# Reordered edge-loop schedule on the PE and Vector engines, and block-number loads without the runtime bounds check

A Trainium2 kernel in raw Bass, reviewed for correctness before it was run.

## The reference

~~~python
import numpy as np
import jax
import jax.numpy as jnp
def _softmax(x, axis=-1):
    return jax.nn.softmax(x, axis=axis)
def _gelu(x):
    return jax.nn.gelu(x, approximate=True)
def _silu(x):
    return jax.nn.silu(x)
def _sigmoid(x):
    return jax.nn.sigmoid(x)
def _layernorm(x, axis=-1, eps=1e-05):
    m = jnp.mean(x, axis=axis, keepdims=True)
    v = jnp.var(x, axis=axis, keepdims=True)
    return (x - m) / jnp.sqrt(v + eps)
def _scatter_add(tgt, idx, src, axis=0):
    return tgt.at[idx].add(src)
def _segment_sum(src, seg, n):
    return jax.ops.segment_sum(src, seg, n)
kernel_name = 'mk_gnn_preln_d1_gnn_r32_bf7e59'
def setup_inputs(seed: int=0):
    np.random.seed(seed)
    _w = jnp.asarray
    def _rec_inputs():
        import jax
        import jax.numpy as jnp
        _gk = jax.random.key(seed)
        x = -0.000202 + 1 * jax.random.normal(jax.random.fold_in(_gk, 1), (3125, 128), jnp.float32)
        _s = jax.random.randint(jax.random.fold_in(_gk, 2), (50000,), 0, 3125, jnp.int32)
        _d = jax.random.randint(jax.random.fold_in(_gk, 3), (50000,), 0, 3125, jnp.int32)
        _loop = jnp.arange(3125, dtype=jnp.int32)
        src = jnp.concatenate([_s, _d, _loop])
        dst = jnp.concatenate([_d, _s, _loop])
        _o = jnp.argsort(dst, stable=True)
        src = src[_o]
        dst = dst[_o]
        return (x, src, dst)
    x, src, dst = _rec_inputs()
    def _L0_gnn_setup():
        import jax, jax.numpy as jnp
        import numpy as np
        N, E, D, H, L, FF = (50000, 15625, 128, 8, 2, 512)
        HD = D // H
        def _layernorm(x, g, b):
            mu = jnp.mean(x, axis=-1, keepdims=True)
            var = jnp.mean(jnp.square(x - mu), axis=-1, keepdims=True)
            return (x - mu) * jax.lax.rsqrt(var + 1e-05) * g + b
        def _forward(edge_index, x, Wq, bq, Wk, bk, Wv, bv, Wo, bo, Wpos, bpos, Wdeg, bdeg, ln1_g, ln1_b, ln2_g, ln2_b, W1, b1, W2, b2):
            n = x.shape[0]
            loops = jnp.arange(n, dtype=edge_index.dtype)
            src = jnp.concatenate([edge_index[0], loops])
            dst = jnp.concatenate([edge_index[1], loops])
            scale = np.float32(np.sqrt(HD))
            for l in range(L):
                xn = _layernorm(x, ln1_g[l], ln1_b[l])
                deg = jax.ops.segment_sum(jnp.ones_like(src, dtype=x.dtype), src, num_segments=n)
                deg = (deg - deg.mean()) / (jnp.std(deg, ddof=1) + 1e-06)
                pos = xn @ Wpos[l] + bpos[l] + deg[:, None] * Wdeg[l][0] + bdeg[l]
                xp = xn + pos
                q = (xp @ Wq[l] + bq[l]).reshape(n, H, HD)
                k = (xp @ Wk[l] + bk[l]).reshape(n, H, HD)
                v = (xp @ Wv[l] + bv[l]).reshape(n, H, HD)
                att = jnp.einsum('ehd,ehd->eh', q[dst], k[src]) / scale
                att = jnp.nan_to_num(jnp.clip(att, -50.0, 50.0), nan=0.0, posinf=50.0, neginf=-50.0)
                m = jax.ops.segment_max(att, dst, num_segments=n)
                ex = jnp.exp(att - m[dst])
                s = jax.ops.segment_sum(ex, dst, num_segments=n)
                alpha = ex / (s[dst] + 1e-16)
                msg = (v[src] * alpha[:, :, None]).reshape(-1, D)
                aggr = jax.ops.segment_sum(msg, dst, num_segments=n)
                x = x + (aggr @ Wo[l] + bo[l])
                h = jax.nn.gelu(_layernorm(x, ln2_g[l], ln2_b[l]) @ W1[l] + b1[l], approximate=False)
                x = x + (h @ W2[l] + b2[l])
            return x
        key = jax.random.key(seed)
        ks = jax.random.split(key, 16)
        inp = {'x': jax.random.normal(ks[0], (N, D), jnp.float32), 'edge_index': jax.random.randint(ks[1], (2, E), 0, N, jnp.int32)}
        def w(k, shape, fan_in):
            return jax.random.normal(k, shape, jnp.float32) / np.float32(np.sqrt(fan_in))
        inp['Wq'] = w(ks[2], (L, D, D), D)
        inp['Wk'] = w(ks[3], (L, D, D), D)
        inp['Wv'] = w(ks[4], (L, D, D), D)
        inp['Wo'] = w(ks[5], (L, D, D), D)
        inp['Wpos'] = w(ks[6], (L, D, D), D)
        inp['Wdeg'] = w(ks[7], (L, 1, D), 1)
        inp['W1'] = w(ks[8], (L, D, FF), D)
        inp['W2'] = w(ks[9], (L, FF, D), FF)
        for name, shape in [('bq', (L, D)), ('bk', (L, D)), ('bv', (L, D)), ('bo', (L, D)), ('bpos', (L, D)), ('bdeg', (L, D)), ('ln1_b', (L, D)), ('ln2_b', (L, D)), ('b1', (L, FF)), ('b2', (L, D))]:
            inp[name] = jnp.zeros(shape, jnp.float32)
        inp['ln1_g'] = jnp.ones((L, D), jnp.float32)
        inp['ln2_g'] = jnp.ones((L, D), jnp.float32)
        return inp
    _L0_gnn_all = _L0_gnn_setup()
    _L0_gnn_in = {k: v for k, v in _L0_gnn_all.items() if k in ('Wq', 'bq', 'Wk', 'bk', 'Wv', 'bv', 'Wo', 'bo', 'Wpos', 'bpos', 'Wdeg', 'bdeg', 'ln1_g', 'ln1_b', 'ln2_g', 'ln2_b', 'W1', 'b1', 'W2', 'b2')}
    del _L0_gnn_all
    return {'x': x, 'src': src, 'dst': dst, 'L0_gnn_Wq': _L0_gnn_in['Wq'], 'L0_gnn_bq': _L0_gnn_in['bq'], 'L0_gnn_Wk': _L0_gnn_in['Wk'], 'L0_gnn_bk': _L0_gnn_in['bk'], 'L0_gnn_Wv': _L0_gnn_in['Wv'], 'L0_gnn_bv': _L0_gnn_in['bv'], 'L0_gnn_Wo': _L0_gnn_in['Wo'], 'L0_gnn_bo': _L0_gnn_in['bo'], 'L0_gnn_Wpos': _L0_gnn_in['Wpos'], 'L0_gnn_bpos': _L0_gnn_in['bpos'], 'L0_gnn_Wdeg': _L0_gnn_in['Wdeg'], 'L0_gnn_bdeg': _L0_gnn_in['bdeg'], 'L0_gnn_ln1_g': _L0_gnn_in['ln1_g'], 'L0_gnn_ln1_b': _L0_gnn_in['ln1_b'], 'L0_gnn_ln2_g': _L0_gnn_in['ln2_g'], 'L0_gnn_ln2_b': _L0_gnn_in['ln2_b'], 'L0_gnn_W1': _L0_gnn_in['W1'], 'L0_gnn_b1': _L0_gnn_in['b1'], 'L0_gnn_W2': _L0_gnn_in['W2'], 'L0_gnn_b2': _L0_gnn_in['b2']}
def reference(x, src, dst, L0_gnn_Wq, L0_gnn_bq, L0_gnn_Wk, L0_gnn_bk, L0_gnn_Wv, L0_gnn_bv, L0_gnn_Wo, L0_gnn_bo, L0_gnn_Wpos, L0_gnn_bpos, L0_gnn_Wdeg, L0_gnn_bdeg, L0_gnn_ln1_g, L0_gnn_ln1_b, L0_gnn_ln2_g, L0_gnn_ln2_b, L0_gnn_W1, L0_gnn_b1, L0_gnn_W2, L0_gnn_b2):
    import jax
    import jax.numpy as jnp
    def _L0_gnn_ref(x, edge_index, Wq, bq, Wk, bk, Wv, bv, Wo, bo, Wpos, bpos, Wdeg, bdeg, ln1_g, ln1_b, ln2_g, ln2_b, W1, b1, W2, b2):
        import jax, jax.numpy as jnp
        import numpy as np
        N, E, D, H, L, FF = (50000, 15625, 128, 8, 2, 512)
        HD = D // H
        def _layernorm(x, g, b):
            mu = jnp.mean(x, axis=-1, keepdims=True)
            var = jnp.mean(jnp.square(x - mu), axis=-1, keepdims=True)
            return (x - mu) * jax.lax.rsqrt(var + 1e-05) * g + b
        def _forward(edge_index, x, Wq, bq, Wk, bk, Wv, bv, Wo, bo, Wpos, bpos, Wdeg, bdeg, ln1_g, ln1_b, ln2_g, ln2_b, W1, b1, W2, b2):
            n = x.shape[0]
            loops = jnp.arange(n, dtype=edge_index.dtype)
            src = jnp.concatenate([edge_index[0], loops])
            dst = jnp.concatenate([edge_index[1], loops])
            scale = np.float32(np.sqrt(HD))
            for l in range(L):
                xn = _layernorm(x, ln1_g[l], ln1_b[l])
                deg = jax.ops.segment_sum(jnp.ones_like(src, dtype=x.dtype), src, num_segments=n)
                deg = (deg - deg.mean()) / (jnp.std(deg, ddof=1) + 1e-06)
                pos = xn @ Wpos[l] + bpos[l] + deg[:, None] * Wdeg[l][0] + bdeg[l]
                xp = xn + pos
                q = (xp @ Wq[l] + bq[l]).reshape(n, H, HD)
                k = (xp @ Wk[l] + bk[l]).reshape(n, H, HD)
                v = (xp @ Wv[l] + bv[l]).reshape(n, H, HD)
                att = jnp.einsum('ehd,ehd->eh', q[dst], k[src]) / scale
                att = jnp.nan_to_num(jnp.clip(att, -50.0, 50.0), nan=0.0, posinf=50.0, neginf=-50.0)
                m = jax.ops.segment_max(att, dst, num_segments=n)
                ex = jnp.exp(att - m[dst])
                s = jax.ops.segment_sum(ex, dst, num_segments=n)
                alpha = ex / (s[dst] + 1e-16)
                msg = (v[src] * alpha[:, :, None]).reshape(-1, D)
                aggr = jax.ops.segment_sum(msg, dst, num_segments=n)
                x = x + (aggr @ Wo[l] + bo[l])
                h = jax.nn.gelu(_layernorm(x, ln2_g[l], ln2_b[l]) @ W1[l] + b1[l], approximate=False)
                x = x + (h @ W2[l] + b2[l])
            return x
        return _forward(edge_index, x, Wq, bq, Wk, bk, Wv, bv, Wo, bo, Wpos, bpos, Wdeg, bdeg, ln1_g, ln1_b, ln2_g, ln2_b, W1, b1, W2, b2)
    edge_index = jnp.stack([src, dst])
    h = jnp.maximum(_layernorm(x, axis=-1), 0.0)
    x = x + _L0_gnn_ref(h, edge_index, L0_gnn_Wq, L0_gnn_bq, L0_gnn_Wk, L0_gnn_bk, L0_gnn_Wv, L0_gnn_bv, L0_gnn_Wo, L0_gnn_bo, L0_gnn_Wpos, L0_gnn_bpos, L0_gnn_Wdeg, L0_gnn_bdeg, L0_gnn_ln1_g, L0_gnn_ln1_b, L0_gnn_ln2_g, L0_gnn_ln2_b, L0_gnn_W1, L0_gnn_b1, L0_gnn_W2, L0_gnn_b2)
    return x
_drawn_inputs = setup_inputs
def setup_inputs(seed=0):
    import zlib
    import numpy as np
    out = dict(_drawn_inputs(seed))
    spreads = {'L0_gnn_bq': (0.0, 0.1),
     'L0_gnn_bk': (0.0, 0.1),
     'L0_gnn_bv': (0.0, 0.1),
     'L0_gnn_bo': (0.0, 0.1),
     'L0_gnn_bpos': (0.0, 0.1),
     'L0_gnn_bdeg': (0.0, 0.1),
     'L0_gnn_ln1_g': (1.0, 0.2),
     'L0_gnn_ln1_b': (0.0, 0.1),
     'L0_gnn_ln2_g': (1.0, 0.2),
     'L0_gnn_ln2_b': (0.0, 0.1),
     'L0_gnn_b1': (0.0, 0.1),
     'L0_gnn_b2': (0.0, 0.1)}
    factors = {}
    for name, (base, spread) in spreads.items():
        noise = np.random.default_rng([zlib.crc32(name.encode()), seed]).standard_normal(out[name].shape)
        drawn = base * np.exp(spread * noise) if base else spread * noise
        out[name] = jnp.asarray(drawn.astype(out[name].dtype))
    for name, factor in factors.items():
        out[name] = (out[name] * factor).astype(out[name].dtype)
    return out
~~~

## The kernel before

This version passed the check below.

~~~python
from contextlib import ExitStack
import numpy as np
import concourse.bass as bass
from concourse import mybir
F32 = mybir.dt.float32
BF16 = mybir.dt.bfloat16
I32 = mybir.dt.int32
U32 = mybir.dt.uint32
U8 = mybir.dt.uint8
ALU = mybir.AluOpType
ACT = mybir.ActivationFunctionType
AX = mybir.AxisListType.X
ENG = mybir.EngineType
P = 128
N, D, H, L, FF = 3125, 128, 8, 2, 512
HD = D // H
E = 103125
BLOCKS = -(-N // P)
NP = BLOCKS * P
TAIL = N - (BLOCKS - 1) * P
TILES = -(-E // P)
G = 4
RING = 4
STEPS = TILES - 1 + BLOCKS
ROUNDS = -(-STEPS // (G * RING))
GROUPS = ROUNDS * RING
STEPS_P = GROUPS * G
TILES_P = STEPS_P - (BLOCKS - 1)
SC = -(-(STEPS_P + G * RING) // P)
TC = -(-TILES_P // P)
FC = FF // P
CONSTS = 14
KV = 2 * D
AGG = D + H
CB = 4
CHUNKS = [(c * CB, min(CB, BLOCKS - c * CB)) for c in range(-(-BLOCKS // CB))]
NCH = len(CHUNKS)
HT = 8
HSTEPS = TILES_P // HT
W_POS, W_QKV, W_O, W_1, W_2 = 0, D, 4 * D, 5 * D, 5 * D + FF
W_COLS = W_2 + FC * D
V_G1, V_B1, V_G2, V_B2, V_POS, V_DEG, V_FF = range(W_COLS, W_COLS + 7)
W_ALL = V_FF + FC
R_QKV, R_O, R_2 = 0, 3 * D, 4 * D
R_ALL = 5 * D
def given(g, low, high=GROUPS * L * G):
    return not isinstance(g, int) or low <= g < high
def build(nc, x_in, src_tiles, dst_tiles, dst_last, weights, rows, wdeg_in, out):
    with ExitStack() as ctx:
        def sb(name, shape, dt=F32):
            return ctx.enter_context(nc.sbuf_tensor(name, shape, dt))
        def sem(name):
            return ctx.enter_context(nc.semaphore(name))
        bank = [ctx.enter_context(nc.psum_tensor(f"bank{i}", [P, 512], F32)) for i in range(8)]
        kv_table = [nc.dram_tensor(f"kv_table{l}", [NP, KV], F32, kind="Internal").ap() for l in range(L)]
        block_dram = nc.dram_tensor("block_dram", [SC * P], I32, kind="Internal").ap()
        deg_dram = nc.dram_tensor("deg_dram", [NP], F32, kind="Internal").ap()
        iota_free = sb("iota_free", [P, P])
        iota_bf = sb("iota_bf", [P, P], BF16)
        ones = sb("ones", [P, P])
        ident = sb("ident", [P, P])
        ident_bf = sb("ident_bf", [P, P], BF16)
        eps = sb("eps", [P, 1])
        zeros = sb("zeros", [P, BLOCKS * H])
        valid = sb("valid", [P, BLOCKS])
        w = [sb(f"w{l}", [P, W_ALL]) for l in range(L)]
        row = [sb(f"row{l}", [P, R_ALL]) for l in range(L)]
        wdeg = sb("wdeg", [1, L, D])
        pos_bias = sb("pos_bias", [P, L])
        x0 = sb("x0", [P, BLOCKS, D])
        x = sb("x", [P, BLOCKS, D])
        xn = sb("xn", [P, BLOCKS, D])
        xnT = sb("xnT", [P, NP])
        qkv = sb("qkv", [P, BLOCKS, 3 * D])
        qp = sb("qp", [P, BLOCKS, 3, D], BF16)
        qres = sb("qres", [P, 2, CB, D])
        agg = sb("agg", [P, BLOCKS, AGG])
        stats = sb("stats", [P, BLOCKS, 6])
        mv = sb("mv", [P, BLOCKS, 2])
        std = sb("std", [P, BLOCKS])
        rstd = sb("rstd", [P, BLOCKS])
        loop_att = sb("loop_att", [P, BLOCKS * H])
        loop_nan = sb("loop_nan", [P, BLOCKS * H], U8)
        rsum = sb("rsum", [P, BLOCKS, H])
        degrow = sb("degrow", [1, NP])
        rel = sb("rel", [P, SC * P])
        srcidx = sb("srcidx", [P, SC * P], U32)
        blockrow = sb("blockrow", [1, SC * P], I32)
        idx = sb("idx", [P, RING, G], U32)
        kvr = sb("kvr", [P, RING, G, KV])
        onehot = sb("onehot", [P, RING, G, P])
        onehotT = sb("onehotT", [P, 2, G, P], BF16)
        prod = sb("prod", [P, G, D])
        att = sb("att", [P, 2, G * H])
        attc = sb("attc", [P, 2, G * H])
        attnan = sb("attnan", [P, 2, G * H], U8)
        msg = sb("msg", [P, 2, G, AGG])
        last_i = sb("last_i", [P, TC], I32)
        last_f = sb("last_f", [P, TC])
        thr = sb("thr", [P, BLOCKS - 1])
        blockno = sb("blockno", [P, BLOCKS - 1])
        before = sb("before", [P, BLOCKS - 1, TC])
        count = sb("count", [P, BLOCKS - 1])
        first = sb("first", [P, BLOCKS - 1])
        stepno = sb("stepno", [P, SC])
        begun = sb("begun", [P, SC, BLOCKS - 1])
        block = sb("block", [P, SC])
        block128 = sb("block128", [P, SC])
        tileno = sb("tileno", [P, SC], U32)
        blockT = sb("blockT", [SC, P], I32)
        deg = sb("deg", [P, BLOCKS])
        degsq = sb("degsq", [P, BLOCKS])
        degsum = sb("degsum", [P, 1])
        degstd = sb("degstd", [P, 1])
        degT = sb("degT", [BLOCKS, P])
        hT = qkv[:].rearrange("p b c -> p (b c)")[:, 0:2 * FC * 512].rearrange("p (u f n) -> p u f n", u=2, f=FC)
        src_nat = xnT[:, 0:TILES_P].bitcast(I32)
        part_i = xnT[:, TILES_P:2 * TILES_P].bitcast(I32)
        lo = xnT[:, 2 * TILES_P:3 * TILES_P]
        step_dst = kvr[:].rearrange("p r g c -> p (r g c)")[:, 0:SC * P].bitcast(I32)
        step_src = kvr[:].rearrange("p r g c -> p (r g c)")[:, SC * P:2 * SC * P].bitcast(I32)
        xn_flat = xn[:].rearrange("p b c -> p (b c)")
        step_dst_f = xn_flat[:, 0:SC * P]
        step_src_f = xn_flat[:, SC * P:2 * SC * P]
        hi = xn_flat[:, 2 * SC * P:2 * SC * P + TILES_P // 2].bitcast(BF16)
        agg_bf = agg[:].rearrange("p b c -> p (b c)").bitcast(BF16)
        oh_lo = agg_bf[:, 0:2 * HT * P].rearrange("p (u j n) -> p u j n", u=2, j=HT)
        oh_hi = agg_bf[:, 2 * HT * P:2 * HT * (P + BLOCKS)].rearrange("p (u j n) -> p u j n", u=2, j=HT)
        s_x = sem("s_x")
        s_last = sem("s_last")
        s_src = sem("s_src")
        s_w = sem("s_w")
        s_const = sem("s_const")
        s_chain = sem("s_chain")
        s_count = sem("s_count")
        s_first_ps = sem("s_first_ps")
        s_block = sem("s_block")
        s_blockT_ps = sem("s_blockT_ps")
        s_blockT = sem("s_blockT")
        s_blockrow = sem("s_blockrow")
        s_tileno = sem("s_tileno")
        s_rows = sem("s_rows")
        s_rows_f = sem("s_rows_f")
        s_rowsT_ps = sem("s_rowsT_ps")
        s_rowsT = sem("s_rowsT")
        s_digits = sem("s_digits")
        s_hist_oh = sem("s_hist_oh")
        s_hist_mm = sem("s_hist_mm")
        s_degsum = sem("s_degsum")
        s_degsum_ps = sem("s_degsum_ps")
        s_degstd = sem("s_degstd")
        s_deg = sem("s_deg")
        s_degT_ps = sem("s_degT_ps")
        s_degT = sem("s_degT")
        s_degrow = sem("s_degrow")
        s_stats = sem("s_stats")
        s_var = sem("s_var")
        s_std = sem("s_std")
        s_rstd = sem("s_rstd")
        s_xn = sem("s_xn")
        s_tp = sem("s_tp")
        s_xnT = sem("s_xnT")
        s_xp_ps = sem("s_xp_ps")
        s_xpT = sem("s_xpT")
        s_qkv_ps = sem("s_qkv_ps")
        s_qkv = sem("s_qkv")
        s_q1 = sem("s_q1")
        s_r1 = sem("s_r1")
        s_q2 = sem("s_q2")
        s_q3 = sem("s_q3")
        s_table = sem("s_table")
        s_loop_att = sem("s_loop_att")
        s_loop_ex = sem("s_loop_ex")
        s_agg0 = sem("s_agg0")
        s_rsum = sem("s_rsum")
        s_norm = sem("s_norm")
        s_o_ps = sem("s_o_ps")
        s_o = sem("s_o")
        s_ff1 = sem("s_ff1")
        s_gelu = sem("s_gelu")
        s_y_ps = sem("s_y_ps")
        s_y = sem("s_y")
        s_bias = sem("s_bias")
        s_final = sem("s_final")
        s_out = sem("s_out")
        s_idx = [sem(f"s_idx{r}") for r in range(RING)]
        s_kv = [sem(f"s_kv{r}") for r in range(RING)]
        s_seen = sem("s_seen")
        s_oh = sem("s_oh")
        s_ohT_ps = sem("s_ohT_ps")
        s_ohT = sem("s_ohT")
        s_qe = sem("s_qe")
        s_prod = sem("s_prod")
        s_att = sem("s_att")
        s_clip = sem("s_clip")
        s_attc = sem("s_attc")
        s_ex = sem("s_ex")
        s_msg = sem("s_msg")
        s_agg_ps = sem("s_agg_ps")
        s_agg = sem("s_agg")
        def chunk_cols(c):
            b0, nb = CHUNKS[c]
            return slice(b0 * P, (b0 + nb) * P)
        def chunk_bank(i, c):
            return bank[i][:, 0:CHUNKS[c][1] * D].rearrange("p (b c) -> p b c", c=D)
        def chunk_blocks(t, c):
            b0, nb = CHUNKS[c]
            return t[:, b0:b0 + nb, :]
        def tp_no(l, phase, c):
            return (l * 3 + phase) * NCH + c
        def xn_no(n, c):
            return n * BLOCKS + CHUNKS[c][0] + CHUNKS[c][1]
        def agg_bank(r, j):
            return bank[4 + 2 * (r % 2) + j // 2][:, j % 2 * AGG:(j % 2 + 1) * AGG]
        def read_blocks(engine, g):
            return nc.values_load_multi_w_load_instructions(blockrow[0:1, bass.ds(g * G, G)], engines=(engine,), min_val=0, max_val=BLOCKS - 1)[1]
        program = ctx.enter_context(nc.Block())
        @program.sync
        def _(sp):
            sp.dma_start(last_i[:], dst_last).then_inc(s_last, 16)
            sp.dma_start(src_nat, src_tiles.rearrange("t e -> (t e)").rearrange("(p t) -> p t", p=P)).then_inc(s_src, 16)
            sp.dma_start(x0[:], x_in.rearrange("(b p) c -> p b c", p=P)).then_inc(s_x, 16)
            for l in range(L):
                sp.dma_start(w[l][:], weights[l]).then_inc(s_w, 16)
                sp.dma_start(row[l][:], rows[l:l + 1, :].broadcast_to([P, R_ALL])).then_inc(s_w, 16)
            sp.dma_start(wdeg[:], wdeg_in).then_inc(s_w, 16)
            sp.wait_ge(s_blockT, 1)
            sp.dma_start(block_dram.rearrange("(c i) -> c i", i=P), blockT[:]).then_inc(s_blockrow, 16)
            sp.wait_ge(s_blockrow, 16)
            sp.dma_start(blockrow[:], block_dram.rearrange("(a i) -> a i", a=1)).then_inc(s_blockrow, 16)
            sp.wait_ge(s_degT, 1)
            sp.dma_start(deg_dram.rearrange("(b i) -> b i", i=P), degT[:]).then_inc(s_degrow, 16)
            sp.wait_ge(s_degrow, 16)
            sp.dma_start(degrow[:], deg_dram.rearrange("(a i) -> a i", a=1)).then_inc(s_degrow, 16)
            for l in range(L):
                table = kv_table[l].rearrange("(b p) c -> p b c", p=P)
                for c, (b0, nb) in enumerate(CHUNKS):
                    sp.wait_ge(s_qkv, l * BLOCKS + b0 + nb)
                    sp.dma_start(table[:, b0:b0 + nb, :], qkv[:, b0:b0 + nb, D:3 * D]).then_inc(s_table, 16)
            for c, (b0, nb) in enumerate(CHUNKS):
                sp.wait_ge(s_final, c + 1)
                if b0 + nb < BLOCKS:
                    sp.dma_start(out[b0 * P:(b0 + nb) * P, :].rearrange("(b p) c -> p b c", p=P), x0[:, b0:b0 + nb, :]).then_inc(s_out, 16)
                else:
                    sp.dma_start(out[b0 * P:N, :], x0[0:TAIL, b0, :]).then_inc(s_out, 16)
            sp.wait_ge(s_out, 16 * NCH)
        @program.gpsimd
        def _(pool):
            def iota(t, pattern, base, per_partition=0):
                pool.iota(t[:], pattern, base=base, channel_multiplier=per_partition, allow_small_or_imprecise_dtypes=True).then_inc(s_const, 1)
            iota(thr, [[P, BLOCKS - 1]], P)
            iota(blockno, [[1, BLOCKS - 1]], 1)
            iota(stepno, [[P, SC]], 0, 1)
            iota(iota_free, [[1, P]], 0)
            iota(iota_bf, [[1, P]], 0)
            for t, value in ((ones, 1.0), (ident, 0.0), (ident_bf, 0.0), (valid, 1.0), (eps, 1e-5), (zeros, 0.0)):
                pool.memset(t[:], value).then_inc(s_const, 1)
            pool.wait_ge(s_const, 11)
            pool.affine_select(out=ident[:], in_=ident[:], compare_op=ALU.not_equal, fill=1.0, base=0, pattern=[[-1, P]], channel_multiplier=1).then_inc(s_const, 1)
            pool.affine_select(out=ident_bf[:], in_=ident_bf[:], compare_op=ALU.not_equal, fill=1.0, base=0, pattern=[[-1, P]], channel_multiplier=1).then_inc(s_const, 1)
            pool.affine_select(out=valid[:], in_=valid[:], compare_op=ALU.is_ge, fill=0.0, base=N - 1, pattern=[[-P, BLOCKS]], channel_multiplier=-1).then_inc(s_const, 1)
            pool.wait_ge(s_tileno, 1)
            for rows_of, tiles in ((step_dst, dst_tiles), (step_src, src_tiles)):
                for c in range(SC):
                    pool.indirect_dma_start(rows_of[:, c * P:(c + 1) * P], None, tiles, bass.IndirectOffsetOnAxis(ap=tileno[:, c:c + 1], axis=0)).then_inc(s_rows, 16)
            for l in range(L):
                pool.wait_ge(s_table, 16 * NCH * (l + 1))
                with pool.Fori(0, ROUNDS) as it:
                    for r in range(RING):
                        pool.wait_ge(s_idx[r], it + (l * ROUNDS + 1))
                        pool.sem_inc(s_seen, 1)
                        for j in range(G):
                            pool.indirect_dma_start(kvr[:, r, j, :], None, kv_table[l], bass.IndirectOffsetOnAxis(ap=idx[:, r, j:j + 1], axis=0)).then_inc(s_kv[r], 16)
        @program.tensor
        def _(pe):
            pe.wait_ge(s_const, CONSTS)
            pe.wait_ge(s_count, 1)
            pe.matmul(bank[0][:, 0:BLOCKS - 1], ones[:], count[:], start=True, stop=True).then_inc(s_first_ps, 1)
            pe.wait_ge(s_block, 1)
            pe.transpose(bank[1][0:SC, 0:P], block[:], ident[:]).then_inc(s_blockT_ps, 1)
            def hist_step(k, buf, start=False, stop=False):
                pe.wait_ge(s_hist_oh, k + 1)
                for j in range(HT):
                    mm = pe.matmul(bank[2][:, 0:BLOCKS], oh_lo[:, buf, j, :], oh_hi[:, buf, j, :], start=start and j == 0, stop=stop and j == HT - 1)
                mm.then_inc(s_hist_mm, 1)
            hist_step(0, 0, start=True)
            with pe.Fori(0, HSTEPS // 2 - 1) as i:
                hist_step(2 * i + 1, 1)
                hist_step(2 * i + 2, 0)
            for k in range(2 * (HSTEPS // 2) - 1, HSTEPS):
                hist_step(k, k % 2, stop=k == HSTEPS - 1)
            pe.wait_ge(s_degsum, 1)
            pe.matmul(bank[0][:, 0:1], ones[:], degsum[:], start=True, stop=True).then_inc(s_degsum_ps, 1)
            pe.wait_ge(s_deg, 1)
            pe.transpose(bank[1][0:BLOCKS, 0:P], deg[:], ident[:]).then_inc(s_degT_ps, 1)
            for k in range(2 * SC):
                pe.wait_ge(s_rows_f, k + 1)
                if k >= 2:
                    pe.wait_ge(s_rowsT, k - 1)
                rows_f = step_dst_f if k < SC else step_src_f
                pe.transpose(bank[3 + k % 2][:, 0:P], rows_f[:, k % SC * P:(k % SC + 1) * P], ident[:]).then_inc(s_rowsT_ps, 1)
            def turn(l, phase, c, n=None):
                if n is None:
                    pe.wait_ge(s_norm, l * NCH + c + 1)
                else:
                    pe.wait_ge(s_xn, xn_no(n, c))
                t = tp_no(l, phase, c)
                if t >= 2:
                    pe.wait_ge(s_xnT, t - 1)
                b0, nb = CHUNKS[c]
                for b in range(nb):
                    mm = pe.transpose(bank[t % 2][:, b * P:(b + 1) * P], xn[:, b0 + b, :], ident[:])
                mm.then_inc(s_tp, 1)
            def pos(l, c):
                pe.wait_ge(s_xnT, tp_no(l, 0, c) + 1)
                if c >= 2:
                    pe.wait_ge(s_xpT, l * NCH + c - 1)
                o = bank[2 + c % 2][:, 0:CHUNKS[c][1] * P]
                pe.matmul(o, w[l][:, W_POS:W_POS + D], xnT[:, chunk_cols(c)], start=True, stop=False)
                pe.matmul(o, wdeg[0:1, l, :], degrow[0:1, chunk_cols(c)], start=False, stop=True).then_inc(s_xp_ps, 1)
            def project(l, c):
                pe.wait_ge(s_xpT, l * NCH + c + 1)
                b0, nb = CHUNKS[c]
                for b in range(b0, b0 + nb):
                    if b >= 4:
                        pe.wait_ge(s_qkv, l * BLOCKS + b - 3)
                    pe.matmul(bank[4 + b % 4][:, 0:3 * D], xnT[:, b * P:(b + 1) * P], w[l][:, W_QKV:W_QKV + 3 * D], start=True, stop=True).then_inc(s_qkv_ps, 1)
            def edge_turn(l, g, r):
                n = l * GROUPS + g
                pe.wait_ge(s_oh, n + 1)
                view = onehot[:, r, :, :].bitcast(BF16).rearrange("p j (n two) -> p j n two", two=2)
                for j in range(G):
                    mm = pe.transpose(bank[r % 2][:].bitcast(BF16)[:, j * P:(j + 1) * P], view[:, j, :, 1], ident_bf[:])
                mm.then_inc(s_ohT_ps, 1)
            def edge_q(l, g, r):
                n = l * GROUPS + g
                blocks = read_blocks(ENG.PE, g)
                pe.wait_ge(s_ohT, n + 1)
                for j in range(G):
                    for part in range(3):
                        mm = pe.matmul(bank[2 + r % 2][:, j * D:(j + 1) * D], onehotT[:, r % 2, j, :],
                                       qp[:, bass.ds(blocks[j], 1), part, :].rearrange("p a c -> p (a c)"), start=part == 0, stop=part == 2)
                mm.then_inc(s_qe, 1)
            def edge_sum(l, g, r):
                n = l * GROUPS + g
                pe.wait_ge(s_msg, n + 1)
                for j in range(G):
                    mm = pe.matmul(agg_bank(r, j), onehot[:, r, j, :], msg[:, r % 2, j, :], start=True, stop=True)
                mm.then_inc(s_agg_ps, 1)
            def edge_iteration(l, g, r):
                if given(g, 0, GROUPS - 2):
                    edge_turn(l, g + 2, (r + 2) % RING)
                if given(g, 0, GROUPS - 1):
                    edge_q(l, g + 1, (r + 1) % RING)
                if given(g, 1):
                    edge_sum(l, g - 1, (r - 1) % RING)
            def attention_out(l, c):
                pe.wait_ge(s_xnT, tp_no(l, 1, c) + 1)
                if c >= 2:
                    pe.wait_ge(s_o, l * NCH + c - 1)
                b0, nb = CHUNKS[c]
                for b in range(nb):
                    mm = pe.matmul(bank[2 + c % 2][:, b * D:(b + 1) * D], xnT[:, (b0 + b) * P:(b0 + b + 1) * P], w[l][:, W_O:W_O + D], start=True, stop=True)
                mm.then_inc(s_o_ps, 1)
            def hidden(l, c):
                pe.wait_ge(s_xnT, tp_no(l, 2, c) + 1)
                for f in range(FC):
                    if c >= 1:
                        pe.wait_ge(s_gelu, (l * NCH + c - 1) * FC + f + 1)
                    pe.matmul(bank[4 + f][:, 0:CHUNKS[c][1] * P], w[l][:, W_1 + f * P:W_1 + (f + 1) * P], xnT[:, chunk_cols(c)], start=True, stop=True).then_inc(s_ff1, 1)
            def ff_out(l, c):
                pe.wait_ge(s_gelu, (l * NCH + c + 1) * FC)
                if c >= 2:
                    pe.wait_ge(s_y, l * NCH + c - 1)
                for b in range(CHUNKS[c][1]):
                    for f in range(FC):
                        mm = pe.matmul(bank[2 + c % 2][:, b * D:(b + 1) * D], hT[:, c % 2, f, b * P:(b + 1) * P], w[l][:, W_2 + f * D:W_2 + (f + 1) * D], start=f == 0, stop=f == FC - 1)
                mm.then_inc(s_y_ps, 1)
            pe.wait_ge(s_w, 16 * (2 * L + 1))
            pe.wait_ge(s_degrow, 32)
            pe.wait_ge(s_blockrow, 32)
            for l in range(L):
                turn(l, 0, 0, n=2 * l + 1)
                for c in range(NCH):
                    if c + 1 < NCH:
                        turn(l, 0, c + 1, n=2 * l + 1)
                    pos(l, c)
                    if c >= 1:
                        project(l, c - 1)
                project(l, NCH - 1)
                pe.wait_ge(s_q3, (l + 1) * NCH)
                edge_turn(l, 0, 0)
                edge_turn(l, 1, 1)
                edge_q(l, 0, 0)
                for g in range(RING):
                    edge_iteration(l, g, g)
                with pe.Fori(1, ROUNDS - 1) as it:
                    for r in range(RING):
                        edge_iteration(l, it * RING + r, r)
                for r in range(RING):
                    edge_iteration(l, GROUPS - RING + r, r)
                edge_sum(l, GROUPS - 1, RING - 1)
                turn(l, 1, 0)
                for c in range(NCH):
                    if c + 1 < NCH:
                        turn(l, 1, c + 1)
                    attention_out(l, c)
                turn(l, 2, 0, n=2 * l + 2)
                for c in range(NCH):
                    if c + 1 < NCH:
                        turn(l, 2, c + 1, n=2 * l + 2)
                    hidden(l, c)
                    if c >= 1:
                        ff_out(l, c - 1)
                ff_out(l, NCH - 1)
        @program.scalar
        def _(act):
            def root_var(n):
                act.wait_ge(s_var, (n + 1) * BLOCKS)
                act.activation(std[:], mv[:, :, 1], ACT.Sqrt, bias=eps[:]).then_inc(s_std, 1)
            act.wait_ge(s_const, CONSTS)
            act.wait_ge(s_degsum_ps, 1)
            act.activation(degstd[:], bank[0][:, 0:1], ACT.Sqrt, scale=1.0 / (N - 1)).then_inc(s_degstd, 1)
            root_var(0)
            def untranspose(l, phase, c, gain=None, shift=None):
                t = tp_no(l, phase, c)
                act.wait_ge(s_tp, t + 1)
                source = bank[t % 2][:, 0:CHUNKS[c][1] * P]
                if gain is None:
                    act.copy(xnT[:, chunk_cols(c)], source).then_inc(s_xnT, 1)
                else:
                    act.activation(xnT[:, chunk_cols(c)], source, ACT.Identity, bias=w[l][:, shift:shift + 1], scale=w[l][:, gain:gain + 1]).then_inc(s_xnT, 1)
            def q_first(l, c):
                act.wait_ge(s_qkv, l * BLOCKS + CHUNKS[c][0] + CHUNKS[c][1])
                act.copy(chunk_blocks(qp[:, :, 0, :], c), chunk_blocks(qkv[:, :, 0:D], c)).then_inc(s_q1, 1)
            def q_second(l, c):
                act.wait_ge(s_r1, l * NCH + c + 1)
                act.copy(chunk_blocks(qp[:, :, 1, :], c), qres[:, c % 2, 0:CHUNKS[c][1], :]).then_inc(s_q2, 1)
            def edge_copy(l, g, r):
                n = l * GROUPS + g
                act.wait_ge(s_ohT_ps, n + 1)
                act.copy(onehotT[:, r % 2, :, :].rearrange("p j e -> p (j e)"), bank[r % 2][:].bitcast(BF16)[:, 0:G * P]).then_inc(s_ohT, 1)
            def edge_exp(l, g, r):
                n = l * GROUPS + g
                act.wait_ge(s_attc, n + 1)
                act.activation(msg[:, r % 2, :, D:AGG], attc[:, r % 2, :].rearrange("p (j h) -> p j h", h=H), ACT.Exp).then_inc(s_ex, 1)
            def edge_iteration(l, g, r):
                edge_exp(l, g, r)
                if given(g, 0, GROUPS - 2):
                    edge_copy(l, g + 2, (r + 2) % RING)
            def gelu(l, c):
                for f in range(FC):
                    act.wait_ge(s_ff1, (l * NCH + c) * FC + f + 1)
                    if c >= 2:
                        act.wait_ge(s_y_ps, l * NCH + c - 1)
                    n = CHUNKS[c][1] * P
                    act.activation(hT[:, c % 2, f, 0:n], bank[4 + f][:, 0:n], ACT.Gelu, bias=w[l][:, V_FF + f:V_FF + f + 1]).then_inc(s_gelu, 1)
            act.wait_ge(s_w, 16 * (2 * L + 1))
            for l in range(L):
                root_var(2 * l + 1)
                untranspose(l, 0, 0, V_G1, V_B1)
                for c in range(NCH + 2):
                    if c + 1 < NCH:
                        untranspose(l, 0, c + 1, V_G1, V_B1)
                    if 0 <= c - 1 < NCH:
                        q_first(l, c - 1)
                    if 0 <= c - 2:
                        q_second(l, c - 2)
                act.wait_ge(s_loop_att, l + 1)
                act.activation(agg[:, :, D:AGG], loop_att[:].rearrange("p (b h) -> p b h", h=H), ACT.Exp).then_inc(s_loop_ex, 1)
                edge_copy(l, 0, 0)
                edge_copy(l, 1, 1)
                for g in range(RING):
                    edge_iteration(l, g, g)
                with act.Fori(1, ROUNDS - 1) as it:
                    for r in range(RING):
                        edge_iteration(l, it * RING + r, r)
                for r in range(RING):
                    edge_iteration(l, GROUPS - RING + r, r)
                for c in range(NCH):
                    untranspose(l, 1, c)
                root_var(2 * l + 2)
                untranspose(l, 2, 0, V_G2, V_B2)
                for c in range(NCH):
                    if c + 1 < NCH:
                        untranspose(l, 2, c + 1, V_G2, V_B2)
                    gelu(l, c)
        @program.vector
        def _(dve):
            links = [0]
            def link(instruction):
                links[0] += 1
                instruction.then_inc(s_chain, 1)
                dve.wait_ge(s_chain, links[0])
            dve.wait_ge(s_last, 16)
            link(dve.tensor_copy(last_f[:], last_i[:]))
            dve.wait_ge(s_const, CONSTS)
            link(dve.tensor_tensor(before[:], last_f[:].unsqueeze(1).broadcast_to([P, BLOCKS - 1, TC]), thr[:].unsqueeze(2).broadcast_to([P, BLOCKS - 1, TC]), ALU.is_lt))
            dve.tensor_reduce(count[:], before[:], AX, ALU.add).then_inc(s_count, 1)
            dve.wait_ge(s_first_ps, 1)
            link(dve.tensor_tensor(first[:], bank[0][:, 0:BLOCKS - 1], blockno[:], ALU.add))
            link(dve.tensor_tensor(begun[:], first[:].unsqueeze(1).broadcast_to([P, SC, BLOCKS - 1]), stepno[:].unsqueeze(2).broadcast_to([P, SC, BLOCKS - 1]), ALU.is_le))
            dve.tensor_reduce(block[:], begun[:], AX, ALU.add).then_inc(s_block, 1)
            dve.wait_ge(s_block, 1)
            link(dve.tensor_tensor(stepno[:], stepno[:], block[:], ALU.subtract))
            dve.tensor_scalar(tileno[:], stepno[:], float(TILES_P - 1), None, ALU.min).then_inc(s_tileno, 1)
            link(dve.tensor_scalar(block128[:], block[:], float(P), None, ALU.mult))
            dve.wait_ge(s_blockT_ps, 1)
            dve.tensor_copy(blockT[:], bank[1][0:SC, 0:P]).then_inc(s_blockT, 1)
            dve.wait_ge(s_src, 16)
            link(dve.tensor_scalar(part_i, src_nat, P - 1, None, ALU.bitwise_and))
            link(dve.tensor_copy(lo, part_i))
            link(dve.tensor_scalar(part_i, src_nat, 7, None, ALU.logical_shift_right))
            dve.tensor_copy(hi, part_i).then_inc(s_digits, 1)
            dve.wait_ge(s_digits, 1)
            def hist_step(k, buf, t0):
                if not isinstance(k, int) or k >= 2:
                    dve.wait_ge(s_hist_mm, k - 1)
                dve.tensor_tensor(oh_hi[:, buf, :, :], iota_bf[:, 0:BLOCKS].unsqueeze(1).broadcast_to([P, HT, BLOCKS]),
                                  hi[:, bass.ds(t0, HT)].unsqueeze(2).broadcast_to([P, HT, BLOCKS]), ALU.is_equal)
                for j in range(HT):
                    ins = dve.tensor_scalar(oh_lo[:, buf, j, :], iota_bf[:], lo[:, bass.ds(t0 + j, 1)], None, ALU.is_equal)
                ins.then_inc(s_hist_oh, 1)
            hist_step(0, 0, 0)
            hist_step(1, 1, HT)
            with dve.Fori(1, HSTEPS // 2) as i:
                hist_step(2 * i, 0, 2 * i * HT)
                hist_step(2 * i + 1, 1, (2 * i + 1) * HT)
            if HSTEPS % 2:
                hist_step(HSTEPS - 1, 0, (HSTEPS - 1) * HT)
            dve.wait_ge(s_hist_mm, HSTEPS)
            link(dve.tensor_scalar(deg[:], bank[2][:, 0:BLOCKS], 1.0 - (E + N) / N, None, ALU.add))
            link(dve.tensor_tensor(deg[:], deg[:], valid[:], ALU.mult))
            link(dve.tensor_tensor(degsq[:], deg[:], deg[:], ALU.mult))
            dve.tensor_reduce(degsum[:], degsq[:], AX, ALU.add).then_inc(s_degsum, 1)
            dve.wait_ge(s_degstd, 1)
            link(dve.tensor_scalar(degstd[:], degstd[:], 1e-6, None, ALU.add))
            link(dve.reciprocal(degstd[:], degstd[:]))
            dve.tensor_scalar(deg[:], deg[:], degstd[:], None, ALU.mult).then_inc(s_deg, 1)
            dve.wait_ge(s_degT_ps, 1)
            dve.tensor_copy(degT[:], bank[1][0:BLOCKS, 0:P]).then_inc(s_degT, 1)
            dve.wait_ge(s_rows, 16 * 2 * SC)
            for c in range(SC):
                dve.tensor_scalar(step_dst_f[:, c * P:(c + 1) * P], step_dst[:, c * P:(c + 1) * P], block128[:, c:c + 1], None, ALU.subtract).then_inc(s_rows_f, 1)
            for c in range(SC):
                dve.tensor_copy(step_src_f[:, c * P:(c + 1) * P], step_src[:, c * P:(c + 1) * P]).then_inc(s_rows_f, 1)
            for k in range(2 * SC):
                dve.wait_ge(s_rowsT_ps, k + 1)
                dve.tensor_copy((rel if k < SC else srcidx)[:, k % SC * P:(k % SC + 1) * P], bank[3 + k % 2][:, 0:P]).then_inc(s_rowsT, 1)
            dve.wait_ge(s_rowsT, 2 * SC)
            link(dve.tensor_copy(rel[:, STEPS_P:STEPS_P + G * RING], rel[:, 0:G * RING]))
            link(dve.tensor_copy(srcidx[:, STEPS_P:STEPS_P + G * RING], srcidx[:, 0:G * RING]))
            def norm_stats(n, c, source):
                b0, nb = CHUNKS[c]
                for b in range(b0, b0 + nb):
                    dve.bn_stats(stats[:, b, :], source[:, b, :]).then_inc(s_stats, 1)
                dve.wait_ge(s_stats, n * BLOCKS + b0 + nb)
                for b in range(b0, b0 + nb):
                    dve.bn_aggr(mv[:, b, :], stats[:, b, :]).then_inc(s_var, 1)
            def normalise(n, target, source):
                dve.wait_ge(s_std, n + 1)
                dve.reciprocal(rstd[:], std[:]).then_inc(s_rstd, 1)
                dve.wait_ge(s_rstd, n + 1)
                for b in range(BLOCKS):
                    dve.tensor_scalar(target[:, b, :], source[:, b, :], mv[:, b, 0:1], rstd[:, b:b + 1], ALU.subtract, ALU.mult).then_inc(s_xn, 1)
            dve.wait_ge(s_x, 16)
            for c in range(NCH):
                norm_stats(0, c, x0)
            normalise(0, x, x0)
            dve.wait_ge(s_xn, BLOCKS)
            link(dve.tensor_scalar(x[:], x[:], 0.0, None, ALU.max))
            for c in range(NCH):
                norm_stats(1, c, x)
            dve.wait_ge(s_w, 16 * (2 * L + 1))
            for l in range(L):
                link(dve.tensor_tensor(pos_bias[:, l:l + 1], w[l][:, V_POS:V_POS + 1], w[l][:, V_DEG:V_DEG + 1], ALU.add))
                link(dve.tensor_scalar(w[l][:, W_QKV:W_QKV + D], w[l][:, W_QKV:W_QKV + D], HD ** -0.5, None, ALU.mult))
                link(dve.tensor_scalar(row[l][:, R_QKV:R_QKV + D], row[l][:, R_QKV:R_QKV + D], HD ** -0.5, None, ALU.mult))
            def position(l, c):
                dve.wait_ge(s_xp_ps, l * NCH + c + 1)
                cols = chunk_cols(c)
                dve.scalar_tensor_tensor(out=xnT[:, cols], in0=bank[2 + c % 2][:, 0:CHUNKS[c][1] * P], scalar=pos_bias[:, l:l + 1],
                                         in1=xnT[:, cols], op0=ALU.add, op1=ALU.add).then_inc(s_xpT, 1)
            def qkv_bias(l, c):
                b0, nb = CHUNKS[c]
                for b in range(b0, b0 + nb):
                    dve.wait_ge(s_qkv_ps, l * BLOCKS + b + 1)
                    dve.tensor_tensor(qkv[:, b, :], bank[4 + b % 4][:, 0:3 * D], row[l][:, R_QKV:R_QKV + 3 * D], ALU.add).then_inc(s_qkv, 1)
            def q_rest(l, c):
                dve.wait_ge(s_q1, l * NCH + c + 1)
                if l or c >= 2:
                    dve.wait_ge(s_q3, l * NCH + c - 1)
                dve.tensor_tensor(qres[:, c % 2, 0:CHUNKS[c][1], :], chunk_blocks(qkv[:, :, 0:D], c), chunk_blocks(qp[:, :, 0, :], c), ALU.subtract).then_inc(s_r1, 1)
            def q_third(l, c):
                dve.wait_ge(s_q2, l * NCH + c + 1)
                dve.tensor_tensor(chunk_blocks(qp[:, :, 2, :], c), qres[:, c % 2, 0:CHUNKS[c][1], :], chunk_blocks(qp[:, :, 1, :], c), ALU.subtract).then_inc(s_q3, 1)
            def by_head(t):
                return t.rearrange("p b (h d) -> p b h d", d=HD)
            def self_loops(l):
                dve.wait_ge(s_qkv, (l + 1) * BLOCKS)
                link(dve.tensor_tensor(xn[:], qkv[:, :, 0:D], qkv[:, :, D:2 * D], ALU.mult))
                link(dve.tensor_reduce(loop_att[:], xn[:].rearrange("p b (h d) -> p (b h) d", d=HD), AX, ALU.add))
                link(dve.tensor_tensor(loop_nan[:], loop_att[:], loop_att[:], ALU.not_equal))
                link(dve.tensor_scalar(loop_att[:], loop_att[:], -50.0, 50.0, ALU.max, ALU.min))
                dve.copy_predicated(loop_att[:], loop_nan[:], zeros[:]).then_inc(s_loop_att, 1)
                dve.tensor_tensor(x[:], x[:], row[l][:, R_O:R_O + D].unsqueeze(1).broadcast_to([P, BLOCKS, D]), ALU.add).then_inc(s_bias, 1)
                dve.wait_ge(s_loop_ex, l + 1)
                dve.tensor_tensor(by_head(agg[:, :, 0:D]), by_head(qkv[:, :, 2 * D:3 * D]),
                                  agg[:, :, D:AGG].unsqueeze(3).broadcast_to([P, BLOCKS, H, HD]), ALU.mult).then_inc(s_agg0, 1)
                dve.wait_ge(s_agg0, l + 1)
            def edge_onehot(l, g, r):
                dve.tensor_tensor(onehot[:, r, :, :], iota_free[:].unsqueeze(1).broadcast_to([P, G, P]),
                                  rel[:, bass.ds(g * G, G)].unsqueeze(2).broadcast_to([P, G, P]), ALU.is_equal).then_inc(s_oh, 1)
            def edge_stage(g, r):
                dve.tensor_copy(idx[:, r, :], srcidx[:, bass.ds(g * G, G)]).then_inc(s_idx[r], 1)
            def edge_prod(l, g, r, kv_round):
                n = l * GROUPS + g
                dve.wait_ge(s_kv[r], 16 * G * kv_round)
                dve.wait_ge(s_qe, n + 1)
                dve.tensor_tensor(prod[:], kvr[:, r, :, 0:D], bank[2 + r % 2][:].rearrange("p (j c) -> p j c", c=D), ALU.mult).then_inc(s_prod, 1)
            def edge_att(l, g, r):
                n = l * GROUPS + g
                dve.wait_ge(s_prod, n + 1)
                dve.tensor_reduce(att[:, r % 2, :], prod[:].rearrange("p j (h d) -> p (j h) d", d=HD), AX, ALU.add).then_inc(s_att, 1)
            def edge_clip(l, g, r):
                n = l * GROUPS + g
                dve.wait_ge(s_att, n + 1)
                dve.tensor_tensor(attnan[:, r % 2, :], att[:, r % 2, :], att[:, r % 2, :], ALU.not_equal)
                dve.tensor_scalar(attc[:, r % 2, :], att[:, r % 2, :], -50.0, 50.0, ALU.max, ALU.min).then_inc(s_clip, 1)
            def edge_guard(l, g, r):
                dve.copy_predicated(attc[:, r % 2, :], attnan[:, r % 2, :], zeros[:, 0:G * H]).then_inc(s_attc, 1)
            def edge_msg(l, g, r):
                n = l * GROUPS + g
                dve.wait_ge(s_ex, n + 1)
                dve.tensor_tensor(by_head(msg[:, r % 2, :, 0:D]), by_head(kvr[:, r, :, D:KV]),
                                  msg[:, r % 2, :, D:AGG].unsqueeze(3).broadcast_to([P, G, H, HD]), ALU.mult).then_inc(s_msg, 1)
            def edge_add(g, r, j, blocks):
                target = agg[:, bass.ds(blocks[j], 1), :].rearrange("p a c -> p (a c)")
                dve.tensor_tensor(target, target, agg_bank(r, j), ALU.add).then_inc(s_agg, 1)
            def edge_iteration(l, g, r, kv_round):
                n = l * GROUPS + g
                back, older = (r - 1) % RING, (r - 2) % RING
                adds = given(g, 2)
                blocks = read_blocks(ENG.DVE, g - 2) if adds else None
                edge_prod(l, g, r, kv_round)
                if adds:
                    dve.wait_ge(s_agg_ps, n - 1)
                    edge_add(g - 2, older, 0, blocks)
                edge_att(l, g, r)
                if adds:
                    dve.wait_ge(s_agg, (n - 2) * G + 1)
                    edge_add(g - 2, older, 1, blocks)
                edge_clip(l, g, r)
                edge_onehot(l, g + 2, (r + 2) % RING)
                dve.wait_ge(s_clip, n + 1)
                if adds:
                    edge_add(g - 2, older, 2, blocks)
                edge_guard(l, g, r)
                if adds:
                    dve.wait_ge(s_agg, (n - 2) * G + 3)
                    edge_add(g - 2, older, 3, blocks)
                if given(g, 1):
                    edge_msg(l, g - 1, back)
                    dve.wait_ge(s_msg, n)
                    edge_stage(g - 1 + RING, back)
            for r in range(RING):
                edge_stage(r, r)
            edge_onehot(0, 0, 0)
            edge_onehot(0, 1, 1)
            for l in range(L):
                normalise(2 * l + 1, xn, x)
                for c in range(NCH + 3):
                    if c < NCH:
                        position(l, c)
                    if 0 <= c - 1 < NCH:
                        qkv_bias(l, c - 1)
                    if 0 <= c - 2 < NCH:
                        q_rest(l, c - 2)
                    if 0 <= c - 3:
                        q_third(l, c - 3)
                self_loops(l)
                for g in range(RING):
                    edge_iteration(l, g, g, l * ROUNDS + 1)
                with dve.Fori(1, ROUNDS - 1) as it:
                    for r in range(RING):
                        edge_iteration(l, it * RING + r, r, it + (l * ROUNDS + 1))
                for r in range(RING):
                    edge_iteration(l, GROUPS - RING + r, r, (l + 1) * ROUNDS)
                edge_msg(l, GROUPS - 1, RING - 1)
                for g in (GROUPS - 2, GROUPS - 1):
                    blocks = read_blocks(ENG.DVE, g)
                    dve.wait_ge(s_agg_ps, l * GROUPS + g + 1)
                    for j in range(G):
                        dve.wait_ge(s_agg, (l * GROUPS + g) * G + j)
                        edge_add(g, g % RING, j, blocks)
                dve.wait_ge(s_msg, (l + 1) * GROUPS)
                edge_stage(GROUPS - 1 + RING, RING - 1)
                dve.wait_ge(s_agg, (l + 1) * STEPS_P)
                dve.reciprocal(rsum[:], agg[:, :, D:AGG]).then_inc(s_rsum, 1)
                dve.wait_ge(s_rsum, l + 1)
                for c, (b0, nb) in enumerate(CHUNKS):
                    dve.tensor_tensor(by_head(chunk_blocks(xn, c)), by_head(chunk_blocks(agg[:, :, 0:D], c)),
                                      rsum[:, b0:b0 + nb, :].unsqueeze(3).broadcast_to([P, nb, H, HD]), ALU.mult).then_inc(s_norm, 1)
                dve.wait_ge(s_bias, 2 * l + 1)
                for c in range(NCH):
                    dve.wait_ge(s_o_ps, l * NCH + c + 1)
                    dve.tensor_tensor(chunk_blocks(x, c), chunk_blocks(x, c), chunk_bank(2 + c % 2, c), ALU.add).then_inc(s_o, 1)
                    dve.wait_ge(s_o, l * NCH + c + 1)
                    norm_stats(2 * l + 2, c, x)
                normalise(2 * l + 2, xn, x)
                dve.wait_ge(s_xn, (2 * l + 3) * BLOCKS)
                dve.tensor_tensor(x[:], x[:], row[l][:, R_2:R_2 + D].unsqueeze(1).broadcast_to([P, BLOCKS, D]), ALU.add).then_inc(s_bias, 1)
                dve.wait_ge(s_bias, 2 * l + 2)
                for c in range(NCH):
                    dve.wait_ge(s_y_ps, l * NCH + c + 1)
                    dve.tensor_tensor(chunk_blocks(x, c), chunk_blocks(x, c), chunk_bank(2 + c % 2, c), ALU.add).then_inc(s_y, 1)
                    dve.wait_ge(s_y, l * NCH + c + 1)
                    if l + 1 < L:
                        norm_stats(2 * l + 3, c, x)
                    else:
                        dve.tensor_tensor(chunk_blocks(x0, c), chunk_blocks(x0, c), chunk_blocks(x, c), ALU.add).then_inc(s_final, 1)
OUT_SHAPE = (N, D)
def kernel(**inputs):
    import concourse.bacc as bacc
    from concourse.bass_utils import run_bass_kernel_spmd
    def get(name):
        return np.asarray(inputs["L0_gnn_" + name])
    x_pad = np.concatenate([np.asarray(inputs["x"]), np.zeros((NP - N, D), np.float32)])
    pad = TILES_P * P - E
    src_tiles = np.concatenate([np.asarray(inputs["src"]), np.full(pad, NP - 1, np.int32)]).reshape(TILES_P, P)
    dst_tiles = np.concatenate([np.asarray(inputs["dst"]), np.full(pad, NP, np.int32)]).reshape(TILES_P, P)
    dst_last = np.full((TC * P,), NP, np.int32)
    dst_last[:TILES_P] = dst_tiles[:, P - 1]
    dst_last = np.ascontiguousarray(dst_last.reshape(TC, P).T)
    weights = np.concatenate(
        [get("Wpos"), get("Wq"), get("Wk"), get("Wv"), get("Wo"), get("W1"),
         get("W2").reshape(L, FC, P, D).transpose(0, 2, 1, 3).reshape(L, P, FC * D)]
        + [get(v)[:, :, None] for v in ("ln1_g", "ln1_b", "ln2_g", "ln2_b", "bpos", "bdeg")]
        + [get("b1").reshape(L, FC, P).transpose(0, 2, 1)], axis=2)
    rows = np.concatenate([get(v) for v in ("bq", "bk", "bv", "bo", "b2")], axis=1)
    wdeg = get("Wdeg").reshape(1, L, D)
    arrays = {"x_in": x_pad, "src_tiles": src_tiles, "dst_tiles": dst_tiles, "dst_last": dst_last,
              "weights": weights, "rows": rows, "wdeg_in": wdeg}
    arrays = {k: np.ascontiguousarray(a) for k, a in arrays.items()}
    nc = bacc.Bacc("TRN2", target_bir_lowering=False, num_devices=1)
    args = {k: nc.dram_tensor(k, a.shape, mybir.dt.from_np(a.dtype), kind="ExternalInput").ap() for k, a in arrays.items()}
    out = nc.dram_tensor("out", OUT_SHAPE, F32, kind="ExternalOutput").ap()
    build(nc, out=out, **args)
    result = run_bass_kernel_spmd(nc, [arrays], core_ids=[0])
    return result.results[0]["out"]
~~~

## The change

The edge loop is a hand-synchronised software pipeline over 208 groups of four steps per layer. The change shortens its critical chain: the PE now takes the next group's query matmuls and the previous group's aggregation before the one-hot transposes. The Vector engine builds messages right after the product, uses independent accumulator adds to fill the gaps between dependent steps, and builds the one-hot last. The runtime bounds check on block numbers is dropped, because those numbers are counts that lie between 0 and 24 by construction.

~~~diff
--- before.py
+++ after.py
@@ -212,9 +212,10 @@
             return n * BLOCKS + CHUNKS[c][0] + CHUNKS[c][1]
         def agg_bank(r, j):
             return bank[4 + 2 * (r % 2) + j // 2][:, j % 2 * AGG:(j % 2 + 1) * AGG]
         def read_blocks(engine, g):
-            return nc.values_load_multi_w_load_instructions(blockrow[0:1, bass.ds(g * G, G)], engines=(engine,), min_val=0, max_val=BLOCKS - 1)[1]
+            return nc.values_load_multi_w_load_instructions(blockrow[0:1, bass.ds(g * G, G)], engines=(engine,), min_val=0, max_val=BLOCKS - 1,
+                                                             skip_runtime_bounds_check_because="a count of the blocks after the first")[1]
         program = ctx.enter_context(nc.Block())
         @program.sync
         def _(sp):
             sp.dma_start(last_i[:], dst_last).then_inc(s_last, 16)
@@ -331,11 +332,10 @@
                 view = onehot[:, r, :, :].bitcast(BF16).rearrange("p j (n two) -> p j n two", two=2)
                 for j in range(G):
                     mm = pe.transpose(bank[r % 2][:].bitcast(BF16)[:, j * P:(j + 1) * P], view[:, j, :, 1], ident_bf[:])
                 mm.then_inc(s_ohT_ps, 1)
-            def edge_q(l, g, r):
-                n = l * GROUPS + g
-                blocks = read_blocks(ENG.PE, g)
+            def edge_q(l, g, r, blocks):
+                n = l * GROUPS + g
                 pe.wait_ge(s_ohT, n + 1)
                 for j in range(G):
                     for part in range(3):
                         mm = pe.matmul(bank[2 + r % 2][:, j * D:(j + 1) * D], onehotT[:, r % 2, j, :],
@@ -347,14 +347,14 @@
                 for j in range(G):
                     mm = pe.matmul(agg_bank(r, j), onehot[:, r, j, :], msg[:, r % 2, j, :], start=True, stop=True)
                 mm.then_inc(s_agg_ps, 1)
             def edge_iteration(l, g, r):
+                if given(g, 0, GROUPS - 1):
+                    edge_q(l, g + 1, (r + 1) % RING, read_blocks(ENG.PE, g + 1))
+                if given(g, 1):
+                    edge_sum(l, g - 1, (r - 1) % RING)
                 if given(g, 0, GROUPS - 2):
                     edge_turn(l, g + 2, (r + 2) % RING)
-                if given(g, 0, GROUPS - 1):
-                    edge_q(l, g + 1, (r + 1) % RING)
-                if given(g, 1):
-                    edge_sum(l, g - 1, (r - 1) % RING)
             def attention_out(l, c):
                 pe.wait_ge(s_xnT, tp_no(l, 1, c) + 1)
                 if c >= 2:
                     pe.wait_ge(s_o, l * NCH + c - 1)
@@ -390,9 +390,9 @@
                 project(l, NCH - 1)
                 pe.wait_ge(s_q3, (l + 1) * NCH)
                 edge_turn(l, 0, 0)
                 edge_turn(l, 1, 1)
-                edge_q(l, 0, 0)
+                edge_q(l, 0, 0, read_blocks(ENG.PE, 0))
                 for g in range(RING):
                     edge_iteration(l, g, g)
                 with pe.Fori(1, ROUNDS - 1) as it:
                     for r in range(RING):
@@ -641,29 +641,32 @@
                 n = l * GROUPS + g
                 back, older = (r - 1) % RING, (r - 2) % RING
                 adds = given(g, 2)
                 blocks = read_blocks(ENG.DVE, g - 2) if adds else None
+                def add(j):
+                    if adds:
+                        if j == 0:
+                            dve.wait_ge(s_agg_ps, n - 1)
+                        else:
+                            dve.wait_ge(s_agg, (n - 2) * G + j)
+                        edge_add(g - 2, older, j, blocks)
                 edge_prod(l, g, r, kv_round)
-                if adds:
-                    dve.wait_ge(s_agg_ps, n - 1)
-                    edge_add(g - 2, older, 0, blocks)
+                add(0)
+                if given(g, 1):
+                    edge_msg(l, g - 1, back)
+                add(1)
                 edge_att(l, g, r)
-                if adds:
-                    dve.wait_ge(s_agg, (n - 2) * G + 1)
-                    edge_add(g - 2, older, 1, blocks)
+                if given(g, 1):
+                    dve.wait_ge(s_msg, n)
+                    edge_stage(g - 1 + RING, back)
+                add(2)
                 edge_clip(l, g, r)
-                edge_onehot(l, g + 2, (r + 2) % RING)
                 dve.wait_ge(s_clip, n + 1)
-                if adds:
-                    edge_add(g - 2, older, 2, blocks)
+                add(3)
                 edge_guard(l, g, r)
                 if adds:
-                    dve.wait_ge(s_agg, (n - 2) * G + 3)
-                    edge_add(g - 2, older, 3, blocks)
-                if given(g, 1):
-                    edge_msg(l, g - 1, back)
-                    dve.wait_ge(s_msg, n)
-                    edge_stage(g - 1 + RING, back)
+                    dve.wait_ge(s_agg, (n - 1) * G)
+                edge_onehot(l, g + 2, (r + 2) % RING)
             for r in range(RING):
                 edge_stage(r, r)
             edge_onehot(0, 0, 0)
             edge_onehot(0, 1, 1)
~~~

## The check

The check is the build for the chip, then a run in the instruction-level simulator with its race detector on. The run must end, and the outputs must be finite and agree with the reference within bounds. The ways it can end:

A. it passes
B. a data race: two accesses to the same memory (SBUF, PSUM or DRAM) that nothing orders, a PSUM bank conflict among them
C. a semaphore race: a wait that different increments can meet, or an increment or clear that is not ordered with a wait and can change what the wait sees
D. deadlock or hang: instructions wait on each other for ever, whether the build finds the cycle, the simulator stops, or the run times out
E. NaN or inf turns up in an output or on the way
F. wrong values: finite, but they differ from the reference by more than the check allows
G. a read of memory that was never written or still holds another tile's data, or an access out of bounds
H. the build refuses the kernel: no space, an operand or instruction that the hardware rules do not allow, or a check of the builder such as low-precision accumulation
I. the chip stops the program with an error

## The review, before the run

Sizes: BLOCKS=25, GROUPS=208, ROUNDS=52, STEPS_P=832, and n = l*208+g. Only the order inside one iteration moves; every increment is still issued once per group.

**Query banks 2 and 3 (least trusted).** `edge_q(g+1)` overwrites the bank that the Vector engine's `edge_prod(g-1)` read. Before, `edge_turn(g+2)` ran first and its wait on `s_oh` gave that order. Now `edge_q` leads the iteration.
- The order still holds through the previous PE iteration. `edge_turn(g+1)` waited for `s_oh` n+2, which `edge_onehot(g+1)` raises at the end of Vector iteration g-1, after `edge_prod(g-1)`.
- At g=0, bank 3 was last read by `position` for c=5, and `project` waits on `s_xpT` for every chunk.
- At g=206, the turn at g=205 supplies the order.

**Transpose banks 0 and 1, and `onehotT`.** `edge_turn(g+2)` reuses the bank that ACT copied for g. `edge_q(g)` waited for `s_ohT` n+1 before it. ACT's copy g+2 overwrites `onehotT[r % 2]` after `s_ohT_ps` n+3, which follows `edge_q(g)` on the PE. It also follows `edge_prod(g)`, through `s_oh`.

**Aggregation banks 4 to 7.** `edge_sum(g-1)` reuses the banks of g-3.
- It waits for `s_msg` n, raised by `edge_msg(g-1)` in Vector iteration g.
- The adds of g-3 are in iteration g-1, which ends with `dve.wait_ge(s_agg, (n - 1) * G)`.
- `edge_msg` now sits between adds 0 and 1 of group g-2, so the PE may write while those adds read. Groups g-1 and g-2 have opposite parity, so the banks are disjoint.

**`agg` read-modify-write.** Consecutive steps may hit the same block. Add j≥1 waits for (n-2)*4+j, exactly the count after add j-1. The final wait (n-1)*4 covers add 3 before the next iteration's add 0. The epilogue starts at (l*208+206)*4, which matches.

**`onehot` ring.** `edge_onehot(g+2)` overwrites the slot of g-2. Add 0 waited for `s_agg_ps` n-1, so `edge_sum(g-2)` is done. At g=0 and 1 of layer 1, the previous layer's epilogue waited for its last sums.

**`msg`.** `edge_exp(g)` overwrites the half that `edge_sum(g-2)` reads. It waits on `s_attc`, raised by the guard, which follows add 0's wait. `edge_msg(g-1)` uses the other half.

**`kvr` and `idx`.** The restage follows `dve.wait_ge(s_msg, n)`, so V and K of g-1 are consumed. `edge_prod(g-1)` had waited on `s_kv`, so the gathers no longer read `idx`. `s_idx` still gets one increment per slot and round.

**`prod`, `att`, `attc`, `attnan`.** The next product follows the wait on `s_att`. The guard follows `s_clip`. Reuse two groups later follows `s_ex`, waited in `edge_msg`.

**Deadlock.**
- Vector iteration g needs `edge_q(g)` and `edge_sum(g-2)`, both in PE iteration g-1, and `edge_exp(g-1)` from ACT.
- PE iteration g needs ACT's copy g+1, then `edge_msg(g-1)`, then `edge_onehot(g+2)`. The last two come from Vector iteration g, which needs nothing from PE iteration g.
- ACT's copy g+2 follows `edge_exp(g)`, which needs only Vector iteration g. No cycle exists.
- The peeled first and last rounds keep the same `given` limits. PE iteration 207 does only `edge_sum(206)`, then the trailing `edge_sum` finishes.

**Block loads.** Values count begun blocks among 24, so 0..24 always holds; `min_val` and `max_val` remain. What is left is whether the builder accepts the keyword `skip_runtime_bounds_check_because`, and the extra wait expressions' register use. The keyword's specific wording suggests a real interface.

**Numerics.** Operations, operands and the order of additions per block are unchanged.

Chances: A 0.89, B 0.03, C 0.01, D 0.02, E 0.005, F 0.01, G 0.01, H 0.02, I 0.005.
Forecast: A.

## The result

The version passed the check.

## An earlier try

An earlier version of this change failed with a data race:

~~~text
RaceCondition: Single-core race (core 0)
READ(agg) without proper synchronization with prior op WRITE(agg) which is DVE instruction #1203, but this READ is only synchronized with DVE instructions through #1202.
Prior Instruction I-4919 : DVE TensorTensor out=[dt.float32@agg_set:R[DVE_tmp_4924][[3400, 128], [1, 136]]] in=[dt.float32@agg_set:R[DVE_tmp_4924][[3400, 128], [1, 136]], dt.float32@bank5_set+136:[[512, 128], [1, 136]]] op=AluOpType.add  update:S[s_agg]++1
Current Instruction I-4941 : DVE TensorTensor out=[dt.float32@agg_set:R[DVE_tmp_4946][[3400, 128], [1, 136]]] in=[dt.float32@agg_set:R[DVE_tmp_4946][[3400, 128], [1, 136]], dt.float32@bank6_set:[[512, 128], [1, 136]]] op=AluOpType.add  update:S[s_agg]++1
~~~

From that version to this one:

~~~diff
--- before.py
+++ after.py
@@ -663,6 +663,8 @@
                 dve.wait_ge(s_clip, n + 1)
                 add(3)
                 edge_guard(l, g, r)
+                if adds:
+                    dve.wait_ge(s_agg, (n - 1) * G)
                 edge_onehot(l, g + 2, (r + 2) % RING)
             for r in range(RING):
                 edge_stage(r, r)
~~~

## Which parts matter

Each of these was run through the same check:

- the change without its part at lines 216 to 216 (from `return nc.values_load_multi_w_load_instructions(blockrow[0:1, bass.ds(`) of the kernel before: passed the check
- the change without its part at lines 645 to 665 (from `edge_prod(l, g, r, kv_round)`) of the kernel before: passed the check

## Why

**The `agg` adds.** This is the place the runs decide. Consecutive adds may read and write the same block of `agg`, so each must wait for the one before it. Inside a group, `dve.wait_ge(s_agg, (n - 2) * G + j)` does so: the count is exactly the one reached after add j-1. Across iterations, `dve.wait_ge(s_agg, (n - 1) * G)` covers add 3 before the next iteration's add 0.

The earlier try differed from this version only by lacking that last wait, and it failed. The banks in the report fit the pair. `bank5_set+136` is j=3 of an even group, and `bank6_set` is j=0 of an odd one.

The kernel before had no explicit wait there either. After add 3 it issued `edge_msg` and then `dve.wait_ge(s_msg, n)`. The report counts coverage "through" an instruction number, so a wait on a later Vector instruction covers the earlier ones. The change moves that wait ahead of add 2.

After the move, the furthest-reaching wait on a Vector result before add 3 is `dve.wait_ge(s_clip, n + 1)`, on the clip just in front of it; add 3's own wait names the earlier add 2. That fits "only synchronized with DVE instructions through #1202", with the write at #1203. The waits before the next add 0 reach no further. `s_agg_ps` depends on `edge_msg`, which now precedes add 3. `s_qe` and `s_kv` depend on still earlier work.

The old add 2 had the same kind of hidden cover, from `s_clip`, which followed add 1. The new helper gives add 2 its own wait. By code order that wait is needed now, because the clip and the `s_clip` wait now come after add 2, the `s_msg` wait is on `edge_msg`, which precedes add 1, and the `s_att` wait comes after add 2 (not run).

**Query banks 2 and 3.** `edge_q(g+1)` now leads the PE iteration and overwrites what `edge_prod(g-1)` read. The previous PE iteration ends with `edge_turn(g+1)`, which waits for `s_oh` at n+2. `edge_onehot(g+1)` raises that count at the end of Vector iteration g-1, after the product. There is a second cover from g=1 on: `edge_q(g+1)` itself waits on `s_ohT` for ACT's copy g+1, which ACT issues after `edge_exp(g-1)`, and that waits on `s_attc` for the guard of g-1, which follows `edge_prod(g-1)`. From g=2 on there is a third: `edge_sum(g-2)` in the previous PE iteration waits for `edge_msg(g-2)`, which also follows `edge_prod(g-1)`.

**Aggregation banks 4 to 7.** `edge_sum(g-1)` writes after `pe.wait_ge(s_msg, n + 1)`, counted for its own group. That message is built in Vector iteration g, after all adds of g-3, the last readers of those banks. The adds then in progress belong to g-2, which has the other parity.

**Deadlock.** Vector iteration g needs PE iteration g-1. PE iteration g needs Vector iteration g and ACT's copy g+1, which needs the guard of g-1. Nothing points forward.

**Block numbers.** The values count begun blocks among 24, so 0 to 24 is the whole range. The change without the new keyword also passed, so the check does not depend on it.

**What is not settled.** The new PE order with the old Vector order passed. The new Vector order with the old PE order was not run. In the new Vector order no wait other than the last was removed in a run; add 3's own wait looks redundant behind `s_clip` (not run). No run shown measures whether the new order saves time.

## On a chip

The pass leaves the time saved unmeasured, and without the runtime check nothing in the kernel tests for a block number out of range on a chip; this rests on the code. The adds' waits belong there too: the Trainium skill's page "VectorE: DVE Perf Modes" reports stale reads between consecutive Vector instructions with no semaphore. In its measurements one intervening Vector instruction also removed them, and in the loop other Vector instructions stand between the adds, so whether a missing wait would show on a chip here is not known.

## The review in hindsight

The forecast was right. The step that decided it is in the paragraph on `agg`: "The final wait (n-1)*4 covers add 3 before the next iteration's add 0." The earlier try lacks exactly that wait and races there.

Its ranking is off. It called the query banks "least trusted", yet from g=1 on those are ordered at least twice, by `edge_turn` and by `edge_q`'s own wait on `s_ohT`, and from g=2 on also by `edge_sum`'s wait on `s_msg`; the review gives only the first. The `agg` hand-over between iterations hangs on one line. The review checked that the line's count was right but did not say that it replaces the cover the moved `dve.wait_ge(s_msg, n)` used to give. Comparing what followed add 3 before and after the change would have put this place first.

The doubt over the keyword was reasonable and is now closed: the builder accepts it, and the change passes without it as well.

## What to carry to other kernels

When instructions move within one engine's stream, list the accesses that each moved wait covered by accident as well as the one it names: a wait on a later compute instruction also covered that engine's earlier compute instructions. For a read-modify-write chain, check every link, including the one from the last step of an iteration to the first step of the next. The Trainium skill states that issue order on the Vector engine alone does not make such a read safe.
